# A change to a kernel

A Trainium2 kernel in raw Bass. Each change is traced through the code before it is run; then its result is given, and at the end why.

## The inputs

From the reference program:

~~~python
kernel_name = 'mk_flamingo_gated_d1_seqx_r8_08fc00'
~~~

The reference program's inputs, by name, type and shape:

~~~text
x: float32 [64, 128, 128]
ctx_768: float32 [64, 77, 96]
g_xattn: float32 [1]
g_ffn: float32 [1]
L0_xattn_Wq: float32 [128, 128]
L0_xattn_bq: float32 [128]
L0_xattn_Wk: float32 [96, 128]
L0_xattn_bk: float32 [128]
L0_xattn_Wv: float32 [96, 128]
L0_xattn_bv: float32 [128]
L0_xattn_Wo: float32 [128, 128]
L0_xattn_bo: float32 [128]
L0_ffn_router_w: float32 [32, 128]
L0_ffn_router_bias: float32 [32]
L0_ffn_gate_w: float32 [32, 128, 128]
L0_ffn_up_w: float32 [32, 128, 128]
L0_ffn_down_w: float32 [32, 128, 128]
L0_ffn_sgate_w: float32 [512, 128]
L0_ffn_sup_w: float32 [512, 128]
L0_ffn_sdown_w: float32 [128, 512]
~~~

## The kernel

This version passes the check below. Parts that the changes do not touch are left out, as marked.

~~~python
from contextlib import ExitStack
import concourse.bass as bass
from concourse import mybir
F32 = mybir.dt.float32
BF16 = mybir.dt.bfloat16
U32 = mybir.dt.uint32
I32 = mybir.dt.int32
ALU = mybir.AluOpType
ACT = mybir.ActivationFunctionType
AX_X = mybir.AxisListType.X
B, T, D = 64, 128, 128
NKV, CKV = 77, 96
NH = 16
HD = D // NH
CLAMP = 10000.0
EPS = 1e-5
E, H = 32, 128
TOPK = 4
HS = 512
NS = HS // 128
TOKENS = B * T
CHUNKS = B // 4
EARLY = 2
MID = 8
ROW = D + 2
STRIDE = TOKENS + 128
DUMMY = E * STRIDE
XROWS = DUMMY + 128
TILES = 288
U3 = 18
X_PARTS = (2, 14, 16, 32)
TG = TILES // U3
EAT = 20
TW = EAT + U3 + 2
EHALF = 12
PER = 2
UNIT_AT = (6, 14)
PADS_SP = 16
NOWHERE = 1 << 20
C_ID, C_TRI, C_ONE, C_IOTA, C_EOFF, C_T, C_DEST, C_STEP, C_PADD, C_P, C_MASK, C_IND, C_TIND, C_END = (
    0, 128, 256, 384, 416, 448, 468, 472, 476, 477, 478, 482, 490, 498)
W_Q, W_O, W_R, W_SG, W_SU, W_SD, W_END = 0, 128, 256, 288, 800, 1312, 1824
V_RB, V_BO, V_BQ, V_GX, V_GF, V_END = 0, 32, 160, 161, 162, 163
GH = 4
NG = NH // GH
GK = GH * NKV
CH = GK // 128
TAIL = GK - 128 * CH
FILLS = NG * CH // 4 + 1
GC = GH * HD + GH
GS = 4 * GC
def build(nc, x, ctxT, wkv, wts, vecs, consts, gu, dn, out):
    x_rows = nc.dram_tensor("x_rows", (XROWS, ROW), F32).ap()
    y_rows = nc.dram_tensor("y_rows", (TOKENS * TOPK, D), F32).ap()
    tab_dram = nc.dram_tensor("tab_dram", (TG, TW), I32).ap()
    with ExitStack() as stack:
        def sb(name, shape, dt=F32):
            return stack.enter_context(nc.sbuf_tensor(name, shape, dt))
        def sem(name):
            return stack.enter_context(nc.semaphore(name))
        def sems(name, n=2):
            return [sem(f"{name}{i}") for i in range(n)]
        cst = sb("cst", [128, C_END])
        w = sb("w", [128, W_END])
        vec = sb("vec", [128, V_END])
        wkv_sb = sb("wkv_sb", [CKV + 1, 2 * D])
        w_gu = sb("w_gu", [128, E * 2 * H])
        w_dn = sb("w_dn", [128, E * D])
        x_all = sb("x_all", [128, B * D])
        x2T_all = sb("x2T_all", [128, TOKENS])
# ... lines 71 to 78 left out
        ident = cst[:, C_ID:C_ID + 128]
# ... lines 80 to 135 left out
        tab_sb = sb("tab_sb", [1, TG * TW], I32)
        pad = sb("pad", [128, ROW])
        xin = sb("xin", [128, U3, ROW])
        xT = sb("xT", [128, 2, 128])
        sg = sb("sg", [128, 2, H])
        h = sb("h", [128, 2, H])
        hT = sb("hT", [128, 2, 128])
        y_sb = sb("y_sb", [128, U3, D])
        ssg = sb("ssg", [128, 2, 512])
        hs = sb("hs", [128, 2, 512])
        yld = w_gu[:, 0:16 * TOPK * D].rearrange("p (s q k d) -> p s q k d", s=4, q=4, k=TOPK)
        ps = stack.enter_context(nc.psum_tensor("ps", [128, 8, 512], F32))
        bank = [ps[:, i, :] for i in range(8)]
        ps_p, ps_o, ps_f, ps_b = bank[4:8]
        ps_xT, ps_gu, ps_hT, ps_dn, ps_g, ps_u, ps_y = bank[0], bank[1:3], bank[3], bank[4], bank[5], bank[6], bank[7]
        ov = ps[:, 5:7, :].rearrange("p b n -> p (b n)")[:, 0:NG * GS].rearrange("p (g c) -> p g c", c=GS)
        s_cst, s_w, s_vec, s_wkv, s_moe = sem("s_cst"), sem("s_w"), sem("s_vec"), sem("s_wkv"), sem("s_moe")
        s_x = sems("s_x", 4)
# ... lines 154 to 160 left out
        S = {n: sem(n) for n in names.split()}
# ... lines 162 to 165 left out
        t_step, t_tab, t_store, t_load, t_padded, t_padded2, t_basei = (sem(n) for n in (
            "t_step", "t_tab", "t_store", "t_load", "t_padded", "t_padded2", "t_basei"))
        xin_in, y_sent = sems("xin_in", U3), sems("y_sent", U3)
        xT_p, xT_d, gu_p, sg_d, h_d, hT_p, hT_d, dn_p, y_d = (sems(n, PER) for n in (
            "xT_p", "xT_d", "gu_p", "sg_d", "h_d", "hT_p", "hT_d", "dn_p", "y_d"))
        yld_in, out_sent = sems("yld_in", 4), sems("out_sent")
        sg_p, ssg_d, hs_d, sy_p, take_d, acc_d = (sem(n) for n in ("sg_p", "ssg_d", "hs_d", "sy_p", "take_d", "acc_d"))
        def need(eng, s, count):
            if not isinstance(count, int) or count > 0:
                eng.wait_ge(s, count)
        passed = sem("passed")
        half_d = sem("half_d")
        def need_first(eng, s, count):
            need(eng, s, count)
            if not isinstance(count, int):
                eng.sem_inc(passed, 1)
        def pipeline(eng, step):
            for i in range(-2, 4):
                step(i, i % 2, lambda k, i=i: 0 <= i + k < B)
            with eng.Fori(1, B // 4 - 1) as j:
                for u in range(4):
                    step(4 * j + u, u % 2, lambda k: True)
            for i in range(B - 4, B + 3):
                step(i, i % 2, lambda k, i=i: 0 <= i + k < B)
        def upto(m, u, each, slots=2):
            return each * ((m - u) // slots) if isinstance(m, int) else each // slots * (m - u)
        def counts(eng, j, last=0, dma=False):
            per_body, each = (1, 16) if dma else (U3 // PER, 1)
            return [None] * dma + [each * (per_body * j + k) if isinstance(j, int) else eng.to_reg(each * (per_body * j + k))
                    for k in range(0 if dma else -1, last + 1)]
        def tile_done(eng, places, n, u):
            need(eng, places[u % len(places)], n[u // len(places) + 2])
        def after(ins, places, n, u):
            count = n[u // len(places) + 2]
            return ins._wait_ge(places[u % len(places)], count)
        def bodies(body, fori):
            body(0, 0, 0, first=True)
            body(1, 0, 1)
            with fori(1, MID - 1) as c:
                body(2 * c, c, 0)
                body(2 * c + 1, c, 1)
            body(TG - 2, MID - 1, 0)
            body(TG - 1, MID - 1, 1, last=True)
        def numbers(eng, numbers_sb, at, n, top):
            return nc.values_load_multi_w_load_instructions(
                numbers_sb[0:1, bass.ds(at, n)], engines=[eng.engine], min_val=0, max_val=top,
                skip_runtime_bounds_check_because="the table is computed within its bounds")[1]
        block = stack.enter_context(nc.Block())
        @block.sync
        def _(sp):
            xv = x.rearrange("b t d -> t b d")
            def load_x(q):
                first, n = sum(X_PARTS[:q]), X_PARTS[q]
                sp.dma_start(x_all[:, first * D:(first + n) * D].rearrange("p (b d) -> p b d", d=D),
                             xv[:, first:first + n, :]).then_inc(s_x[q], 16)
            def load_ctx(m, u):
                sp.dma_start(ctx_sb[:, u, :], ctxT[:, bass.ds(m * NKV, NKV)]).then_inc(ctx_in[u], 16)
            load_x(0)
            sp.dma_start(vec[:, :], vecs).then_inc(s_vec, 16)
# ... lines 225 to 232 left out
            half = E * H
            later = {0: lambda: load_x(2),
                     1: lambda: load_x(3),
                     2: lambda: sp.dma_start(w_gu[:, 0:half], gu[:, 0:half]).then_inc(s_moe, 16),
                     3: lambda: sp.dma_start(w_gu[:, half:], gu[:, half:]).then_inc(s_moe, 16),
                     B - 4: lambda: sp.dma_start(w[:, W_SG:], wts[:, W_SG:]).then_inc(s_moe, 16),
                     B - 3: lambda: sp.dma_start(w_dn[:, :], dn).then_inc(s_moe, 16)}
            def step(i, u, has):
                if has(2) and not (isinstance(i, int) and i < 0):
                    need(sp, kv_p, i + 1)
                    load_ctx(i + 2, u)
                if isinstance(i, int) and i in later:
                    later[i]()
            pipeline(sp, step)
            sp.wait_ge(t_basei, 1)
            def paddings(e):
                for first in numbers(sp, basei, 4 * e, 4, XROWS - 128):
                    sp.dma_start(x_rows[bass.ds(first, 128), :], pad[:, :]).then_inc(t_padded, 16)
            with sp.Fori(0, 2) as e:
                paddings(e)
            sp.wait_ge(t_tab, 2)
            sp.dma_start(tab_dram, tab[0:TG, :]).then_inc(t_store, 16)
            with sp.Fori(2, PADS_SP // 4) as e:
                paddings(e)
            sp.wait_ge(t_store, 16)
            sp.dma_start(tab_sb[:, :], tab_dram.rearrange("(o n) k -> o (n k)", o=1)).then_inc(t_load, 16)
            sp.wait_ge(t_load, 16)
            sp.wait_ge(t_padded, 16 * (PADS_SP + 1))
            sp.wait_ge(t_padded2, 16 * (E - PADS_SP))
            for u in range(2):
                sp.wait_ge(sent[u], 64 * (B // 2))
            def load_tiles(j):
                firsts = numbers(sp, tab_sb, j * TW, U3, XROWS - 128)
                for u in range(U3):
                    need(sp, y_sent[u], 16 * j)
                    sp.dma_start(xin[:, u, :], x_rows[bass.ds(firsts[u], 128), :]).then_inc(xin_in[u], 16)
            load_tiles(0)
            with sp.Fori(1, TG) as j:
                load_tiles(j)
            for u in range(U3):
                sp.wait_ge(y_sent[u], 16 * TG)
            yv = y_rows.rearrange("(t p k) d -> p t (k d)", p=T, k=TOPK)
            outv = out.rearrange("b t d -> t b d")
            def load_y(c, v):
                if c >= 4:
                    sp.wait_ge(acc_d, c - 3)
                sp.dma_start(yld[:, v, :, :, :].rearrange("p q k d -> p q (k d)"),
                             yv[:, 4 * c:4 * c + 4, :]).then_inc(yld_in[v], 16)
            def store(c, v):
                sp.wait_ge(acc_d, c + 1)
                sp.dma_start(outv[:, 4 * c:4 * c + 4, :],
                             x_all[:, 4 * c * D:4 * (c + 1) * D].rearrange("p (q d) -> p q d", d=D)).then_inc(
                                 out_sent[v], 16)
# ... lines 286 to 291 left out
            for v in range(2):
                sp.wait_ge(out_sent[v], 16 * (CHUNKS // 2))
        @block.gpsimd
        def _(pool):
            pool.wait_ge(s_cst, 16)
            nc.gpsimd.tensor_copy(dest[:, 1, :], cst[:, C_DEST:C_DEST + TOPK]).then_inc(s_dest0, 1)
            nc.gpsimd.memset(pad[:, :], 0.0).then_inc(s_pad, 1)
            pool.wait_ge(s_pad, 1)
            nc.gpsimd.tensor_copy(pad[:, D:D + 1].bitcast(U32), cst[:, C_PADD:C_PADD + 1]).then_inc(s_pad, 2)
            pool.wait_ge(s_b2g, 1)
            pool.wait_ge(s_dest0, 1)
            def step(i, u, has):
                o = 1 - u
                if isinstance(i, int) and i in (-2, 0, 3):
                    for q in {-2: (0,), 0: (1,), 3: (2, 3)}[i]:
                        pool.wait_ge(s_x[q], 16)
                if has(0):
                    need_first(pool, xn_d, i + 1)
                    xi = x_all[:, bass.ds(i * D, D)]
                    nc.gpsimd.tensor_tensor(xi, xi, bias2[:, :], ALU.add).then_inc(xb_d, 1)
                if has(2):
                    m = i + 2
                    need(pool, rs1_d, m + 1)
                    need(pool, xnT_p, m - 1)
                    need_first(pool, xn_d, m)
                    nc.gpsimd.tensor_tensor(xc[:, :], x_all[:, bass.ds(m * D, D)],
                                            mv1[:, u, 0:1].broadcast_to([128, D]), ALU.subtract).then_inc(xc_d, 1)
                    need(pool, xc_d, m + 1)
                    nc.gpsimd.tensor_tensor(xn[:, u, :], xc[:, :], rs1[:, u:u + 1].broadcast_to([128, D]),
                                            ALU.mult).then_inc(xn_d, 1)
                if has(-3):
                    m, v = i - 3, o
                    need(pool, pos_d, m + 1)
                    nc.gpsimd.tensor_tensor(prod[:, :, :], onehot[:, :, :],
                                            pos[:, :].unsqueeze(1).broadcast_to([128, TOPK, E]),
                                            ALU.mult).then_inc(prod_d, 1)
                    need(pool, sent[v], upto(m, v, 64))
                    need_first(pool, dest_d, m)
                    nc.gpsimd.tensor_copy(payload[:, v, :, D:D + 1].rearrange("p k o -> p (k o)").bitcast(U32),
                                          dest[:, 1 - v, :]).then_inc(pidx_d, 1)
                    need(pool, pidx_d, m + 1)
                    nc.gpsimd.tensor_tensor(dest[:, v, :], dest[:, 1 - v, :], cst[:, C_STEP:C_STEP + TOPK],
                                            ALU.add).then_inc(dest_d, 1)
                    need_first(pool, slot_d, m + 1)
                    for k in range(TOPK):
                        nc.gpsimd.indirect_dma_start(
                            x_rows, bass.IndirectOffsetOnAxis(ap=slot[:, v, k:k + 1], axis=0),
                            payload[:, v, k, :], None).then_inc(sent[v], 16)
            pipeline(pool, step)
            def scatter(n, u):
                if u % 2 == 0:
                    need_first(pool, y_d[(u + 1) % PER], n[(u + 1) // PER + 2])
                nc.gpsimd.indirect_dma_start(
                    y_rows, bass.IndirectOffsetOnAxis(ap=xin[:, u, D:D + 1].bitcast(U32), axis=0), y_sb[:, u, :], None,
                    bounds_check=TOKENS * TOPK - 1, oob_is_err=False).then_inc(y_sent[u], 16)
            with pool.Fori(0, TG) as j:
                n = counts(pool, j, U3 // PER)
                for u in range(U3):
                    scatter(n, u)
        @block.scalar
        def _(act):
# ... lines 353 to 359 left out
            def step(i, u, has):
                o = 1 - u
                def relu(n):
                    p = prob[:, u, 2 * n:2 * n + 2, 0:128 * CH]
                    need(act, diff_d, 2 * i + n + 1)
                    nc.scalar.activation(p, p, ACT.Relu, scale=-1.0).then_inc(relu_d, 1)
                def relu_tails():
                    need(act, diff_d, 2 * i)
                    need(act, pt_p, FILLS * (i - 1))
                    nc.scalar.activation(ptail[:, o, :, 0:TAIL], prob[:, o, :, 128 * CH:GK], ACT.Relu,
                                         scale=-1.0).then_inc(relu_d, 1)
                def fill(f):
                    n = 4 if f < FILLS - 1 else NG // 2
                    need(act, pt_p, FILLS * (i - 1) + f + 1)
                    need(act, pv_p, FILLS * (i - 2) + f + 1)
                    nc.scalar.activation(pT[:, f, 0:n, :].rearrange("p a b -> p (a b)"), ps_p[:, 0:n * T], ACT.Exp,
                                         scale=-1.0).then_inc(pt_d, 1)
# ... lines 377 to 431 left out
                if has(-2):
                    need(act, x2T_p, i - 1)
                    need(act, lg_p, i - 2)
                    nc.scalar.copy(x2T[:, :], ps_b[:, 0:T]).then_inc(x2T_d, 1)
                    nc.scalar.copy(x2T_all[:, bass.ds((i - 2) * T, T)], ps_b[:, 0:T]).then_inc(x2Ta_d, 1)
            pipeline(act, step)
            nc.scalar.preload_act_table(ACT.Silu)
            def ssilu(n, u):
                need(act, sg_p, 2 * n + 1)
                need(act, hs_d, n - 1)
                nc.scalar.activation(ssg[:, u % 2, :], bank[u % 2][:, :], ACT.Silu).then_inc(ssg_d, 1)
            act.wait_ge(t_basei, 1)
            for n in range(4 * EARLY):
                if n % 2 == 0:
                    firsts = numbers(act, basei, PADS_SP + 2 * n, 4, XROWS - 128)
                for first in firsts[2 * (n % 2):2 * (n % 2) + 2]:
                    act.dma_start(x_rows[bass.ds(first, 128), :], pad[:, :]).then_inc(t_padded2, 16)
                ssilu(n, n % 4)
            def evac(n, u):
                tile_done(act, xT_p, n, u)
                nc.scalar.copy(xT[:, u % 2, :], ps_xT[:, 0:128]).then_inc(xT_d[u % PER], 1)
            def silu(n, u):
                tile_done(act, gu_p, n, u)
                nc.scalar.activation(sg[:, u % 2, :], ps_gu[u % 2][:, 0:H], ACT.Silu).then_inc(sg_d[u % PER], 1)
            def h_turned(n, u):
                tile_done(act, hT_p, n, u)
                nc.scalar.copy(hT[:, u % 2, :], ps_hT[:, 0:128]).then_inc(hT_d[u % PER], 1)
            def mixed_silu(j, k):
                unit = 4 * (EARLY + j) + k
                need(act, sg_p, 2 * unit + 1)
                need(act, hs_d, unit - 1)
                nc.scalar.activation(ssg[:, k % 2, :], ps_g[:, :], ACT.Silu).then_inc(ssg_d, 1)
            def body(j, c, half, first=False, last=False):
                n = counts(act, j, U3 // PER + 1)
                for u in range(U3):
                    silu(n, u)
                    if not (first and u == 0):
                        h_turned(n, u - 1)
                    if not (last and u >= U3 - 2):
                        evac(n, u + 2)
                    if u in UNIT_AT:
                        mixed_silu(c, 2 * half + UNIT_AT.index(u))
            for u in range(2):
                evac(counts(act, 0, 1), u)
            bodies(body, act.Fori)
            h_turned(counts(act, TG - 1, U3 // PER), U3 - 1)
            with act.Fori(EARLY + MID, CHUNKS) as j:
                for u in range(4):
                    ssilu(4 * j + u, u)
        @block.vector
        def _(dve):
            nc.vector.memset(ptail[:, :, :, :], 0.0).then_inc(s_zero, 1)
# ... lines 484 to 500 left out
            dve.wait_ge(s_tg, 1)
            nc.vector.tensor_scalar(bias2[:, :], vec[:, V_BO:V_BO + D], tg[:, 0:1], None, ALU.mult).then_inc(s_b2g, 1)
            dve.wait_ge(s_base0, 1)
            mask = cst[:, C_MASK:C_MASK + GH].unsqueeze(1).unsqueeze(3).broadcast_to([128, 2, GH, NKV])
            def step(i, u, has):
# ... lines 506 to 514 left out
                if has(2):
                    m = i + 2
                    nc.vector.bn_stats(st1[:, u, :], x_all[:, bass.ds(m * D, D)]).then_inc(st1_d, 1)
                if has(-2):
                    need(dve, rden_d, i - 1)
# ... lines 520 to 529 left out
                def maxima(n):
                    need(dve, s_p, 2 * i + n + 1)
                    nc.vector.reduce_max(mx[:, 2 * GH * n:2 * GH * (n + 1)].rearrange("p (g a) -> p g a", a=GH),
                                         ps[:, 2 * n:2 * n + 2, 0:GK].rearrange("p g (a k) -> p g a k", k=NKV),
                                         AX_X).then_inc(mx_d, 1)
# ... lines 535 to 571 left out
                def difference(n):
                    nc.vector.scalar_tensor_tensor(
                        out=prob[:, u, 2 * n:2 * n + 2, :].rearrange("p g (a k) -> p g a k", a=GH),
                        in0=ps[:, 2 * n:2 * n + 2, 0:GK].rearrange("p g (a k) -> p g a k", k=NKV), scalar=-CLAMP,
                        in1=mxc[:, 2 * GH * n:2 * GH * (n + 1)].rearrange("p (g a) -> p g a", a=GH).unsqueeze(
                            3).broadcast_to([128, 2, GH, NKV]),
                        op0=ALU.max, op1=ALU.subtract).then_inc(diff_d, 1)
# ... lines 579 to 621 left out
            def shared_hidden(n, u):
                need(dve, ssg_d, n + 1)
                need(dve, sg_p, 2 * n + 2)
                need(dve, sy_p, 4 * (n - 1))
                nc.vector.tensor_tensor(hs[:, u % 2, :], ssg[:, u % 2, :], bank[2 + u % 2][:, :],
                                        ALU.mult).then_inc(hs_d, 1)
            def take(c):
                for q in range(4):
                    xq = x_all[:, bass.ds((4 * c + q) * D, D)]
                    need(dve, sy_p, 16 * c + 12 + q + 1)
                    nc.vector.scalar_tensor_tensor(out=xq, in0=bank[4 + q][:, 0:D], scalar=tg[:, 1:2], in1=xq,
                                                   op0=ALU.mult, op1=ALU.add).then_inc(take_d, 1)
            steps = [0]
            def link(ins):
                steps[0] += 1
                ins.then_inc(t_step, 1)
                dve.wait_ge(t_step, steps[0])
# ... lines 639 to 655 left out
            link(nc.vector.reduce_sum(et[:, :], past[:, :, :], AX_X))
            nc.vector.tensor_scalar(tab[:, EAT:TW], et[:, :], float(E - 1), None, ALU.min).then_inc(t_tab, 1)
            shared_hidden(0, 0)
            half = [128, U3, E]
# ... lines 660 to 673 left out
            take(EARLY - 1)
            def hidden(n, u):
                tile_done(dve, sg_d, n, u)
                nc.vector.tensor_tensor(h[:, u % 2, :], sg[:, u % 2, :], ps_gu[u % 2][:, H:2 * H],
                                        ALU.mult).then_inc(h_d[u % PER], 1)
            def result(n, u):
                tile_done(dve, dn_p, n, u)
                nc.vector.tensor_scalar(y_sb[:, u % U3, :], ps_dn[:, 0:D], xin[:, u % U3, D + 1:ROW], None,
                                        ALU.mult).then_inc(y_d[u % PER], 1)
            def mixed_hidden(j, k):
                unit = 4 * (EARLY + j) + k
                need(dve, ssg_d, unit + 1)
                need(dve, sg_p, 2 * unit + 2)
                need(dve, sy_p, 4 * (unit - 1))
                nc.vector.tensor_tensor(hs[:, k % 2, :], ssg[:, k % 2, :], ps_u[:, :], ALU.mult).then_inc(hs_d, 1)
            def mixed_take(j):
                c = EARLY + j
                xs = x_all[:, bass.ds(c * 4 * D, 4 * D)]
                need(dve, sy_p, 16 * c + 16)
                nc.vector.scalar_tensor_tensor(out=xs, in0=ps_y[:, :], scalar=tg[:, 1:2], in1=xs,
                                               op0=ALU.mult, op1=ALU.add).then_inc(take_d, 4)
            def body(j, c, half, first=False, last=False):
                n = counts(dve, j, U3 // PER)
                for u in range(U3):
                    hidden(n, u)
                    if not (first and u < 2):
                        result(n, u - 2)
                    if u - 2 in UNIT_AT:
                        mixed_hidden(c, 2 * half + UNIT_AT.index(u - 2))
                if half:
                    mixed_take(c)
            bodies(body, dve.Fori)
            for u in range(2):
                result(counts(dve, TG), u - 2)
            def combine(c):
                dve.wait_ge(yld_in[c % 4], 16 * (c // 4 + 1))
                dve.wait_ge(take_d, 4 * (c + 1))
                xs = x_all[:, 4 * c * D:4 * (c + 1) * D].rearrange("p (q d) -> p q d", d=D)
                two, one = yld[:, c % 4, :, 0:2, :], yld[:, c % 4, :, 0, :]
                nc.vector.tensor_tensor(two, two, yld[:, c % 4, :, 2:4, :], ALU.add).then_inc(half_d, 1)
                dve.wait_ge(half_d, 2 * c + 1)
                nc.vector.tensor_tensor(one, one, yld[:, c % 4, :, 1, :], ALU.add).then_inc(half_d, 1)
                dve.wait_ge(half_d, 2 * c + 2)
                nc.vector.tensor_tensor(xs, xs, one, ALU.add).then_inc(acc_d, 1)
            late = EARLY + MID
            ready = 0
            for n in range(4 * late, B):
                shared_hidden(n, n % 4)
                if n % 4 == 0 and n > 4 * late:
                    take(n // 4 - 1)
                if n >= 4 * late + 4 and ready < n // 4:
                    combine(ready)
                    ready += 1
            take(CHUNKS - 1)
            for c in range(ready, CHUNKS):
                combine(c)
        @block.tensor
        def _(pe):
# ... lines 732 to 772 left out
                def keys_values():
                    if has(1):
                        m = i + 1
                        need(pe, ctx_in[o], upto(m, o, 16) + 16)
                        need(pe, vt_d, m)
                        for n in range(2):
                            r = nc.tensor.matmul(ps_f[:, n * NKV:(n + 1) * NKV], wkv_sb[:, n * D:(n + 1) * D], ctx_sb[:, o, :],
                                                 start=True, stop=True)
                        r.then_inc(kv_p, 1)
# ... lines 782 to 846 left out
            pipeline(pe, step)
            def shared_up(c, n, u):
                need(pe, ssg_d, n - 1)
                need(pe, hs_d, n - 1)
                for which, (at, bk) in enumerate(((W_SG, u % 2), (W_SU, 2 + u % 2))):
                    nc.tensor.matmul(bank[bk][:, :], w[:, at + 128 * u:at + 128 * (u + 1)],
                                     x2T_all[:, bass.ds(c * 512, 512)], start=True, stop=True).then_inc(sg_p, 1)
            def shared_down(n, u):
                need(pe, hs_d, n + 1)
                for q in range(4):
                    if u == 0:
                        need(pe, take_d, n - 4 + q + 1)
                    nc.tensor.matmul(bank[4 + q][:, 0:D], hs[:, u % 2, q * 128:(q + 1) * 128],
                                     w[:, W_SD + 128 * u:W_SD + 128 * (u + 1)], start=u == 0,
                                     stop=u == NS - 1).then_inc(sy_p, 1)
            pe.wait_ge(s_moe, 64)
            pe.wait_ge(base_d, B)
            pe.wait_ge(x2Ta_d, B)
            shared_up(0, 0, 0)
# ... lines 866 to 868 left out
            shared_down(4 * EARLY - 1, 3)
            pe.wait_ge(take_d, 4 * EARLY)
            pe.wait_ge(t_load, 16)
            def turn_x(n16, n, u):
                if u > 0:
                    tile_done(pe, xT_d, n, u - 1)
                after(nc.tensor.transpose(ps_xT[:, 0:128], xin[:, u % U3, 0:D], ident),
                      xin_in, n16, u).then_inc(xT_p[u % PER], 1)
            def gate_up(n, u, e):
                after(nc.tensor.matmul(ps_gu[u % 2][:, 0:2 * H], xT[:, u % 2, :], w_gu[:, bass.ds(e * (2 * H), 2 * H)],
                                       start=True, stop=True), xT_d, n, u).then_inc(gu_p[u % PER], 1)
            def turn_h(n, u):
                after(nc.tensor.transpose(ps_hT[:, 0:128], h[:, u % 2, :], ident),
                      h_d, n, u).then_inc(hT_p[u % PER], 1)
            def down(n, u, e):
                tile_done(pe, y_d, n, u - 1)
                after(nc.tensor.matmul(ps_dn[:, 0:D], hT[:, u % 2, :], w_dn[:, bass.ds(e * D, D)], start=True,
                                       stop=True), hT_d, n, u).then_inc(dn_p[u % PER], 1)
            def units(j, k):
                unit = 4 * (EARLY + j) + k
                return unit if isinstance(unit, int) else pe.to_reg(unit)
            def mixed_gate(j, k):
                unit = units(j, k)
                nc.tensor.matmul(ps_g[:, :], w[:, W_SG + 128 * k:W_SG + 128 * (k + 1)],
                                 x2T_all[:, bass.ds((EARLY + j) * 512, 512)], start=True,
                                 stop=True)._wait_ge(ssg_d, unit).then_inc(sg_p, 1)
            def mixed_up(j, k):
                unit = units(j, k)
                nc.tensor.matmul(ps_u[:, :], w[:, W_SU + 128 * k:W_SU + 128 * (k + 1)],
                                 x2T_all[:, bass.ds((EARLY + j) * 512, 512)], start=True,
                                 stop=True)._wait_ge(hs_d, unit).then_inc(sg_p, 1)
            def mixed_down(j, k):
                unit = 4 * (EARLY + j) + k
                need(pe, hs_d, unit + 1)
                if k == 0:
                    need(pe, take_d, unit)
                for q in range(4):
                    nc.tensor.matmul(ps_y[:, q * D:(q + 1) * D], hs[:, k % 2, q * 128:(q + 1) * 128],
                                     w[:, W_SD + 128 * k:W_SD + 128 * (k + 1)], start=k == 0 and q == 0,
                                     stop=k == NS - 1 and q == 3).then_inc(sy_p, 1)
            def body(j, c, half, first=False, last=False):
                es = numbers(pe, tab_sb, j * TW + EAT, EHALF, E - 1)
                n, n16 = counts(pe, j, U3 // PER + 1), counts(pe, j, 2, dma=True)
                for u in range(U3):
                    gate_up(n, u, es[u + 2])
                    if u in UNIT_AT:
                        mixed_gate(c, 2 * half + UNIT_AT.index(u))
                    if u - 1 in UNIT_AT:
                        mixed_up(c, 2 * half + UNIT_AT.index(u - 1))
                    if not (first and u < 2):
                        down(n, u - 2, es[u])
                    if not (first and u == 0):
                        turn_h(n, u - 1)
                    if not (last and u >= U3 - 2):
                        turn_x(n16, n, u + 2)
                    if u - 3 in UNIT_AT:
                        mixed_down(c, 2 * half + UNIT_AT.index(u - 3))
                    if u == EHALF - 3:
                        es = es + numbers(pe, tab_sb, j * TW + EAT + EHALF, U3 + 2 - EHALF, E - 1)
                if last:
                    n = counts(pe, j, U3 // PER)
                    down(n, U3 - 2, es[U3])
                    turn_h(n, U3 - 1)
                    down(n, U3 - 1, es[U3 + 1])
            for u in range(2):
                turn_x(counts(pe, 0, 1, dma=True), counts(pe, 0, 1), u)
            bodies(body, pe.Fori)
            for u in range(PER):
                pe.wait_ge(y_d[u], TILES // PER)
            pe.wait_ge(take_d, 4 * (EARLY + MID))
            first = 4 * (EARLY + MID)
            shared_up(EARLY + MID, first, 0)
            for n in range(first + 1, B):
                shared_up(n // 4, n, n % 4)
                shared_down(n - 1, (n - 1) % 4)
            shared_down(B - 1, 3)
def kernel(**inp):
    import numpy as np
    import concourse.bacc as bacc
    from concourse.bass_utils import run_bass_kernel_spmd as run
    def arr(name):
        return np.asarray(inp[name])
    def rep(v):
        return np.broadcast_to(v, (128, v.size))
    p = np.arange(128)
    f = np.float32
    consts = np.zeros((128, C_END), f)
    consts[:, C_ID:C_ID + 128] = np.eye(128, dtype=f)
    consts[:, C_TRI:C_TRI + 128] = (p[:, None] < p[None, :])
    consts[:, C_ONE:C_ONE + 128] = 1
    consts[:, C_IOTA:C_IOTA + E] = np.arange(E)
    consts[:, C_EOFF:C_EOFF + E] = np.arange(E) * STRIDE
    consts[:, C_T:C_T + U3 + 2] = U3 * p[:, None] + np.arange(-2, U3)
    consts[:, C_DEST:C_DEST + TOPK] = p[:, None] * TOPK + np.arange(TOPK)
    consts[:, C_STEP:C_STEP + TOPK] = T * TOPK
    consts[:, C_PADD] = NOWHERE
    consts[:, C_P] = p
    consts[:, C_MASK:C_MASK + GH] = (p[:, None] // HD % GH == np.arange(GH))
    row = p[:, None] + 128 * np.arange(CH)
    consts[:, C_IND:C_IND + CH * GH] = (row[:, :, None] // NKV == np.arange(GH)).reshape(128, -1)
    for m in range(2):
        head = (128 * CH + np.arange(TAIL)) // NKV
        consts[64 * m:64 * m + TAIL, C_TIND + m * GH:C_TIND + (m + 1) * GH] = head[:, None] == np.arange(GH)
    sd = arr("L0_ffn_sdown_w").T.reshape(NS, 128, D).transpose(1, 0, 2).reshape(128, HS)
    wts = np.concatenate([arr("L0_xattn_Wq"), arr("L0_xattn_Wo"), arr("L0_ffn_router_w").T,
                          arr("L0_ffn_sgate_w").T, arr("L0_ffn_sup_w").T, sd], axis=1)
    vecs = np.concatenate([rep(arr("L0_ffn_router_bias")), rep(arr("L0_xattn_bo")),
                           arr("L0_xattn_bq")[:, None], rep(arr("g_xattn")), rep(arr("g_ffn"))], axis=1)
    ctxT = np.ones((CKV + 1, B * NKV), f)
    ctxT[:CKV] = arr("ctx_768").transpose(2, 0, 1).reshape(CKV, B * NKV)
    wkv = np.concatenate([np.concatenate([arr("L0_xattn_W" + c), arr("L0_xattn_b" + c)[None, :]]) for c in "kv"],
                         axis=1)
    gu = np.concatenate([arr("L0_ffn_gate_w"), arr("L0_ffn_up_w")], axis=1).transpose(2, 0, 1).reshape(D, E * 2 * H)
    dn = arr("L0_ffn_down_w").transpose(2, 0, 1).reshape(H, E * D)
    ins = {
        "x": arr("x"),
        "ctxT": ctxT, "wkv": wkv,
        "wts": wts, "vecs": vecs, "consts": consts, "gu": gu, "dn": dn,
    }
    ins = {k: np.ascontiguousarray(v) for k, v in ins.items()}
    nc = bacc.Bacc("TRN2", target_bir_lowering=False, num_devices=1)
    aps = [nc.dram_tensor(f"in_{k}", v.shape, mybir.dt.from_np(v.dtype), kind="ExternalInput").ap()
           for k, v in ins.items()]
    out = nc.dram_tensor("out", (B, T, D), F32, kind="ExternalOutput").ap()
    build(nc, *aps, out)
    r = run(nc, [{f"in_{k}": v for k, v in ins.items()}], core_ids=[0])
    return r.results[0]["out"]
~~~

## The check

Each version is built for the chip and then run in the instruction-level simulator with its race detector on. The run must end, and the outputs must be finite and agree with the reference within bounds. A version can fail by a data race, a semaphore race, a deadlock, NaN or inf, wrong values, a read of memory that it has not written, or a refusal by the build. The simulator fills memory that was never written with NaN and refuses most reads of bytes that still belong to an earlier tile.

## Change 1, to the kernel above

~~~diff
--- before.py
+++ after.py
@@ -21,7 +21,7 @@
 TOKENS = B * T
 CHUNKS = B // 4
 EARLY = 2
-MID = 8
+MID = 14
 ROW = D + 2
 STRIDE = TOKENS + 128
 DUMMY = E * STRIDE
@@ -34,7 +34,7 @@
 TW = EAT + U3 + 2
 EHALF = 12
 PER = 2
-UNIT_AT = (6, 14)
+UNIT_AT = (1, 5, 9, 13)
 PADS_SP = 16
 NOWHERE = 1 << 20
 C_ID, C_TRI, C_ONE, C_IOTA, C_EOFF, C_T, C_DEST, C_STEP, C_PADD, C_P, C_MASK, C_IND, C_TIND, C_END = (
@@ -64,7 +64,8 @@
         w = sb("w", [128, W_END])
         vec = sb("vec", [128, V_END])
         wkv_sb = sb("wkv_sb", [CKV + 1, 2 * D])
-        w_gu = sb("w_gu", [128, E * 2 * H])
+        moe = sb("moe", [128, 16 * TOPK * D])
+        w_t = moe[:, 0:U3 * 2 * H].rearrange("p (u c) -> p u c", u=U3)
         w_dn = sb("w_dn", [128, E * D])
         x_all = sb("x_all", [128, B * D])
         x2T_all = sb("x2T_all", [128, TOKENS])
@@ -138,16 +139,15 @@
         xin = sb("xin", [128, U3, ROW])
         xT = sb("xT", [128, 2, 128])
         sg = sb("sg", [128, 2, H])
-        h = sb("h", [128, 2, H])
         hT = sb("hT", [128, 2, 128])
         y_sb = sb("y_sb", [128, U3, D])
         ssg = sb("ssg", [128, 2, 512])
         hs = sb("hs", [128, 2, 512])
-        yld = w_gu[:, 0:16 * TOPK * D].rearrange("p (s q k d) -> p s q k d", s=4, q=4, k=TOPK)
+        yld = moe[:, :].rearrange("p (s q k d) -> p s q k d", s=4, q=4, k=TOPK)
         ps = stack.enter_context(nc.psum_tensor("ps", [128, 8, 512], F32))
         bank = [ps[:, i, :] for i in range(8)]
         ps_p, ps_o, ps_f, ps_b = bank[4:8]
-        ps_xT, ps_gu, ps_hT, ps_dn, ps_g, ps_u, ps_y = bank[0], bank[1:3], bank[3], bank[4], bank[5], bank[6], bank[7]
+        ps_xT, ps_gu, ps_dn, ps_g, ps_u, ps_y = (bank[0], bank[3]), bank[1:3], bank[4], bank[5], bank[6], bank[7]
         ov = ps[:, 5:7, :].rearrange("p b n -> p (b n)")[:, 0:NG * GS].rearrange("p (g c) -> p g c", c=GS)
         s_cst, s_w, s_vec, s_wkv, s_moe = sem("s_cst"), sem("s_w"), sem("s_vec"), sem("s_wkv"), sem("s_moe")
         s_x = sems("s_x", 4)
@@ -166,8 +166,8 @@
         t_step, t_tab, t_store, t_load, t_padded, t_padded2, t_basei = (sem(n) for n in (
             "t_step", "t_tab", "t_store", "t_load", "t_padded", "t_padded2", "t_basei"))
         xin_in, y_sent = sems("xin_in", U3), sems("y_sent", U3)
-        xT_p, xT_d, gu_p, sg_d, h_d, hT_p, hT_d, dn_p, y_d = (sems(n, PER) for n in (
-            "xT_p", "xT_d", "gu_p", "sg_d", "h_d", "hT_p", "hT_d", "dn_p", "y_d"))
+        xT_p, xT_d, gu_p, sg_d, hT_d, dn_p, y_d = (sems(n, PER) for n in (
+            "xT_p", "xT_d", "gu_p", "sg_d", "hT_d", "dn_p", "y_d"))
         yld_in, out_sent = sems("yld_in", 4), sems("out_sent")
         sg_p, ssg_d, hs_d, sy_p, take_d, acc_d = (sem(n) for n in ("sg_p", "ssg_d", "hs_d", "sy_p", "take_d", "acc_d"))
         def need(eng, s, count):
@@ -190,7 +190,7 @@
         def upto(m, u, each, slots=2):
             return each * ((m - u) // slots) if isinstance(m, int) else each // slots * (m - u)
         def counts(eng, j, last=0, dma=False):
-            per_body, each = (1, 16) if dma else (U3 // PER, 1)
+            per_body, each = (1, 32) if dma else (U3 // PER, 1)
             return [None] * dma + [each * (per_body * j + k) if isinstance(j, int) else eng.to_reg(each * (per_body * j + k))
                     for k in range(0 if dma else -1, last + 1)]
         def tile_done(eng, places, n, u):
@@ -199,13 +199,10 @@
             count = n[u // len(places) + 2]
             return ins._wait_ge(places[u % len(places)], count)
         def bodies(body, fori):
-            body(0, 0, 0, first=True)
-            body(1, 0, 1)
-            with fori(1, MID - 1) as c:
-                body(2 * c, c, 0)
-                body(2 * c + 1, c, 1)
-            body(TG - 2, MID - 1, 0)
-            body(TG - 1, MID - 1, 1, last=True)
+            body(0, first=True)
+            with fori(1, MID + 1) as j:
+                body(j, mixed=True)
+            body(TG - 1, last=True)
         def numbers(eng, numbers_sb, at, n, top):
             return nc.values_load_multi_w_load_instructions(
                 numbers_sb[0:1, bass.ds(at, n)], engines=[eng.engine], min_val=0, max_val=top,
@@ -233,8 +230,6 @@
             half = E * H
             later = {0: lambda: load_x(2),
                      1: lambda: load_x(3),
-                     2: lambda: sp.dma_start(w_gu[:, 0:half], gu[:, 0:half]).then_inc(s_moe, 16),
-                     3: lambda: sp.dma_start(w_gu[:, half:], gu[:, half:]).then_inc(s_moe, 16),
                      B - 4: lambda: sp.dma_start(w[:, W_SG:], wts[:, W_SG:]).then_inc(s_moe, 16),
                      B - 3: lambda: sp.dma_start(w_dn[:, :], dn).then_inc(s_moe, 16)}
             def step(i, u, has):
@@ -263,8 +258,10 @@
                 sp.wait_ge(sent[u], 64 * (B // 2))
             def load_tiles(j):
                 firsts = numbers(sp, tab_sb, j * TW, U3, XROWS - 128)
+                es = numbers(sp, tab_sb, j * TW + EAT, U3 + 2, E - 1)
                 for u in range(U3):
                     need(sp, y_sent[u], 16 * j)
+                    sp.dma_start(w_t[:, u, :], gu[:, bass.ds(es[u + 2] * (2 * H), 2 * H)]).then_inc(xin_in[u], 16)
                     sp.dma_start(xin[:, u, :], x_rows[bass.ds(firsts[u], 128), :]).then_inc(xin_in[u], 16)
             load_tiles(0)
             with sp.Fori(1, TG) as j:
@@ -449,35 +446,26 @@
                 ssilu(n, n % 4)
             def evac(n, u):
                 tile_done(act, xT_p, n, u)
-                nc.scalar.copy(xT[:, u % 2, :], ps_xT[:, 0:128]).then_inc(xT_d[u % PER], 1)
+                nc.scalar.copy(xT[:, u % 2, :], ps_xT[u % 2][:, 0:128]).then_inc(xT_d[u % PER], 1)
             def silu(n, u):
                 tile_done(act, gu_p, n, u)
                 nc.scalar.activation(sg[:, u % 2, :], ps_gu[u % 2][:, 0:H], ACT.Silu).then_inc(sg_d[u % PER], 1)
-            def h_turned(n, u):
-                tile_done(act, hT_p, n, u)
-                nc.scalar.copy(hT[:, u % 2, :], ps_hT[:, 0:128]).then_inc(hT_d[u % PER], 1)
             def mixed_silu(j, k):
-                unit = 4 * (EARLY + j) + k
+                unit = 4 * (EARLY + j - 1) + k
                 need(act, sg_p, 2 * unit + 1)
                 need(act, hs_d, unit - 1)
                 nc.scalar.activation(ssg[:, k % 2, :], ps_g[:, :], ACT.Silu).then_inc(ssg_d, 1)
-            def body(j, c, half, first=False, last=False):
+            def body(j, first=False, last=False, mixed=False):
                 n = counts(act, j, U3 // PER + 1)
                 for u in range(U3):
                     silu(n, u)
-                    if not (first and u == 0):
-                        h_turned(n, u - 1)
                     if not (last and u >= U3 - 2):
                         evac(n, u + 2)
-                    if u in UNIT_AT:
-                        mixed_silu(c, 2 * half + UNIT_AT.index(u))
+                    if mixed and u in UNIT_AT:
+                        mixed_silu(j, UNIT_AT.index(u))
             for u in range(2):
                 evac(counts(act, 0, 1), u)
             bodies(body, act.Fori)
-            h_turned(counts(act, TG - 1, U3 // PER), U3 - 1)
-            with act.Fori(EARLY + MID, CHUNKS) as j:
-                for u in range(4):
-                    ssilu(4 * j + u, u)
         @block.vector
         def _(dve):
             nc.vector.memset(ptail[:, :, :, :], 0.0).then_inc(s_zero, 1)
@@ -674,34 +662,34 @@
             take(EARLY - 1)
             def hidden(n, u):
                 tile_done(dve, sg_d, n, u)
-                nc.vector.tensor_tensor(h[:, u % 2, :], sg[:, u % 2, :], ps_gu[u % 2][:, H:2 * H],
-                                        ALU.mult).then_inc(h_d[u % PER], 1)
+                nc.vector.tensor_tensor(hT[:, u % 2, :], sg[:, u % 2, :], ps_gu[u % 2][:, H:2 * H],
+                                        ALU.mult).then_inc(hT_d[u % PER], 1)
             def result(n, u):
                 tile_done(dve, dn_p, n, u)
                 nc.vector.tensor_scalar(y_sb[:, u % U3, :], ps_dn[:, 0:D], xin[:, u % U3, D + 1:ROW], None,
                                         ALU.mult).then_inc(y_d[u % PER], 1)
             def mixed_hidden(j, k):
-                unit = 4 * (EARLY + j) + k
+                unit = 4 * (EARLY + j - 1) + k
                 need(dve, ssg_d, unit + 1)
                 need(dve, sg_p, 2 * unit + 2)
                 need(dve, sy_p, 4 * (unit - 1))
                 nc.vector.tensor_tensor(hs[:, k % 2, :], ssg[:, k % 2, :], ps_u[:, :], ALU.mult).then_inc(hs_d, 1)
             def mixed_take(j):
-                c = EARLY + j
+                c = EARLY + j - 1
                 xs = x_all[:, bass.ds(c * 4 * D, 4 * D)]
                 need(dve, sy_p, 16 * c + 16)
                 nc.vector.scalar_tensor_tensor(out=xs, in0=ps_y[:, :], scalar=tg[:, 1:2], in1=xs,
                                                op0=ALU.mult, op1=ALU.add).then_inc(take_d, 4)
-            def body(j, c, half, first=False, last=False):
+            def body(j, first=False, last=False, mixed=False):
                 n = counts(dve, j, U3 // PER)
                 for u in range(U3):
-                    hidden(n, u)
                     if not (first and u < 2):
                         result(n, u - 2)
-                    if u - 2 in UNIT_AT:
-                        mixed_hidden(c, 2 * half + UNIT_AT.index(u - 2))
-                if half:
-                    mixed_take(c)
+                    hidden(n, u)
+                    if mixed and u - 2 in UNIT_AT:
+                        mixed_hidden(j, UNIT_AT.index(u - 2))
+                if mixed:
+                    mixed_take(j)
             bodies(body, dve.Fori)
             for u in range(2):
                 result(counts(dve, TG), u - 2)
@@ -715,17 +703,7 @@
                 nc.vector.tensor_tensor(one, one, yld[:, c % 4, :, 1, :], ALU.add).then_inc(half_d, 1)
                 dve.wait_ge(half_d, 2 * c + 2)
                 nc.vector.tensor_tensor(xs, xs, one, ALU.add).then_inc(acc_d, 1)
-            late = EARLY + MID
-            ready = 0
-            for n in range(4 * late, B):
-                shared_hidden(n, n % 4)
-                if n % 4 == 0 and n > 4 * late:
-                    take(n // 4 - 1)
-                if n >= 4 * late + 4 and ready < n // 4:
-                    combine(ready)
-                    ready += 1
-            take(CHUNKS - 1)
-            for c in range(ready, CHUNKS):
+            for c in range(CHUNKS):
                 combine(c)
         @block.tensor
         def _(pe):
@@ -859,7 +837,7 @@
                     nc.tensor.matmul(bank[4 + q][:, 0:D], hs[:, u % 2, q * 128:(q + 1) * 128],
                                      w[:, W_SD + 128 * u:W_SD + 128 * (u + 1)], start=u == 0,
                                      stop=u == NS - 1).then_inc(sy_p, 1)
-            pe.wait_ge(s_moe, 64)
+            pe.wait_ge(s_moe, 32)
             pe.wait_ge(base_d, B)
             pe.wait_ge(x2Ta_d, B)
             shared_up(0, 0, 0)
@@ -870,35 +848,34 @@
             pe.wait_ge(take_d, 4 * EARLY)
             pe.wait_ge(t_load, 16)
             def turn_x(n16, n, u):
-                if u > 0:
-                    tile_done(pe, xT_d, n, u - 1)
-                after(nc.tensor.transpose(ps_xT[:, 0:128], xin[:, u % U3, 0:D], ident),
+                if u > 1:
+                    tile_done(pe, xT_d, n, u - 2)
+                after(nc.tensor.transpose(ps_xT[u % 2][:, 0:128], xin[:, u % U3, 0:D], ident),
                       xin_in, n16, u).then_inc(xT_p[u % PER], 1)
-            def gate_up(n, u, e):
-                after(nc.tensor.matmul(ps_gu[u % 2][:, 0:2 * H], xT[:, u % 2, :], w_gu[:, bass.ds(e * (2 * H), 2 * H)],
-                                       start=True, stop=True), xT_d, n, u).then_inc(gu_p[u % PER], 1)
-            def turn_h(n, u):
-                after(nc.tensor.transpose(ps_hT[:, 0:128], h[:, u % 2, :], ident),
-                      h_d, n, u).then_inc(hT_p[u % PER], 1)
+            def gate_up(n, u):
+                after(nc.tensor.matmul(ps_gu[u % 2][:, 0:H], w_t[:, u % U3, 0:H], xT[:, u % 2, :],
+                                       start=True, stop=True), xT_d, n, u)
+                nc.tensor.matmul(ps_gu[u % 2][:, H:2 * H], w_t[:, u % U3, H:2 * H], xT[:, u % 2, :],
+                                 start=True, stop=True).then_inc(gu_p[u % PER], 1)
             def down(n, u, e):
                 tile_done(pe, y_d, n, u - 1)
                 after(nc.tensor.matmul(ps_dn[:, 0:D], hT[:, u % 2, :], w_dn[:, bass.ds(e * D, D)], start=True,
                                        stop=True), hT_d, n, u).then_inc(dn_p[u % PER], 1)
             def units(j, k):
-                unit = 4 * (EARLY + j) + k
+                unit = 4 * (EARLY + j - 1) + k
                 return unit if isinstance(unit, int) else pe.to_reg(unit)
             def mixed_gate(j, k):
                 unit = units(j, k)
                 nc.tensor.matmul(ps_g[:, :], w[:, W_SG + 128 * k:W_SG + 128 * (k + 1)],
-                                 x2T_all[:, bass.ds((EARLY + j) * 512, 512)], start=True,
+                                 x2T_all[:, bass.ds((EARLY + j - 1) * 512, 512)], start=True,
                                  stop=True)._wait_ge(ssg_d, unit).then_inc(sg_p, 1)
             def mixed_up(j, k):
                 unit = units(j, k)
                 nc.tensor.matmul(ps_u[:, :], w[:, W_SU + 128 * k:W_SU + 128 * (k + 1)],
-                                 x2T_all[:, bass.ds((EARLY + j) * 512, 512)], start=True,
+                                 x2T_all[:, bass.ds((EARLY + j - 1) * 512, 512)], start=True,
                                  stop=True)._wait_ge(hs_d, unit).then_inc(sg_p, 1)
             def mixed_down(j, k):
-                unit = 4 * (EARLY + j) + k
+                unit = 4 * (EARLY + j - 1) + k
                 need(pe, hs_d, unit + 1)
                 if k == 0:
                     need(pe, take_d, unit)
@@ -906,42 +883,30 @@
                     nc.tensor.matmul(ps_y[:, q * D:(q + 1) * D], hs[:, k % 2, q * 128:(q + 1) * 128],
                                      w[:, W_SD + 128 * k:W_SD + 128 * (k + 1)], start=k == 0 and q == 0,
                                      stop=k == NS - 1 and q == 3).then_inc(sy_p, 1)
-            def body(j, c, half, first=False, last=False):
+            def body(j, first=False, last=False, mixed=False):
                 es = numbers(pe, tab_sb, j * TW + EAT, EHALF, E - 1)
                 n, n16 = counts(pe, j, U3 // PER + 1), counts(pe, j, 2, dma=True)
                 for u in range(U3):
-                    gate_up(n, u, es[u + 2])
-                    if u in UNIT_AT:
-                        mixed_gate(c, 2 * half + UNIT_AT.index(u))
-                    if u - 1 in UNIT_AT:
-                        mixed_up(c, 2 * half + UNIT_AT.index(u - 1))
                     if not (first and u < 2):
                         down(n, u - 2, es[u])
-                    if not (first and u == 0):
-                        turn_h(n, u - 1)
+                    gate_up(n, u)
+                    if mixed and u in UNIT_AT:
+                        mixed_gate(j, UNIT_AT.index(u))
+                    if mixed and u - 1 in UNIT_AT:
+                        mixed_up(j, UNIT_AT.index(u - 1))
                     if not (last and u >= U3 - 2):
                         turn_x(n16, n, u + 2)
-                    if u - 3 in UNIT_AT:
-                        mixed_down(c, 2 * half + UNIT_AT.index(u - 3))
+                    if mixed and u - 3 in UNIT_AT:
+                        mixed_down(j, UNIT_AT.index(u - 3))
                     if u == EHALF - 3:
                         es = es + numbers(pe, tab_sb, j * TW + EAT + EHALF, U3 + 2 - EHALF, E - 1)
                 if last:
                     n = counts(pe, j, U3 // PER)
                     down(n, U3 - 2, es[U3])
-                    turn_h(n, U3 - 1)
                     down(n, U3 - 1, es[U3 + 1])
             for u in range(2):
                 turn_x(counts(pe, 0, 1, dma=True), counts(pe, 0, 1), u)
             bodies(body, pe.Fori)
-            for u in range(PER):
-                pe.wait_ge(y_d[u], TILES // PER)
-            pe.wait_ge(take_d, 4 * (EARLY + MID))
-            first = 4 * (EARLY + MID)
-            shared_up(EARLY + MID, first, 0)
-            for n in range(first + 1, B):
-                shared_up(n // 4, n, n % 4)
-                shared_down(n - 1, (n - 1) % 4)
-            shared_down(B - 1, 3)
 def kernel(**inp):
     import numpy as np
     import concourse.bacc as bacc
~~~

### Trace

1. The diff, hunk by hunk.
- `MID` 8→14; `UNIT_AT` becomes (1, 5, 9, 13).
- `w_gu` is replaced by `moe` [128, 8192]; `w_t` views its first 4608 columns, `yld` all of it; `h` goes.
- `ps_xT` becomes (bank 0, bank 3); `ps_hT`, `h_d`, `hT_p` go.
- `counts`: 32 per DMA body; `bodies`: body 0, loop 1..14 mixed, body 15.
- Sync: the `w_gu` loads go; `load_tiles` adds 20 register loads and a `w_t` DMA on `xin_in[u]`.
- Scalar: `evac` reads `ps_xT[u % 2]`; `h_turned` and the late `ssilu` loop go; units shift by one.
- Vector: `hidden` writes `hT`, `result` moves first, late shared work goes.
- Tensor: `s_moe` 32, `gate_up` becomes two matmuls with swapped operands, `down` moves first, the tail goes.

2. Count indexing. `n[i] = 9j + i − 1` and `tile_done` reads `n[u//2 + 2] = 9j + u//2 + 1`, so it means "tile t = 18j + u finished". For j=1, u=−2 this is 9 on place 0, tile 16. The list lengths are unchanged, and the largest index (11, for `evac(n, 19)`) fits 12 entries.

3. `xin_in`. `n16 = [None, 32j, 32(j+1), 32(j+2)]`; slot u waits 32(j+1), and u = 18, 19 wait 32(j+2). Can later increments meet the wait? The next pair on slot u is issued only after `need(sp, y_sent[u], 16 * j)`, whose scatter follows that tile's transpose. Each threshold is therefore the full total in flight: 32, 256 at j=7, 512 at j=15.

4. Read of `w_t[:, u]`. `gate_up` has no DMA wait of its own, but its first matmul waits `xT_d` of tile t, which follows `evac`, `xT_p`, and the transpose that waited for both DMAs. The second matmul follows it; the Trainium skill, "PSUM — Partial Sum Buffer", states that matmuls start and complete in program order. Overwrite: `y_sent[u] >= 16j` ← scatter ← `y_d` ← `dn_p` ← `hT_d` ← `sg_d` ← `gu_p`, incremented by the second matmul. Both readers of the slot are done by then.

5. Values. The output is `lhsT.T @ rhs` with `w_t` [d, h] and `xT` [d, token], giving [h, token]. The product is hT, as `down` needs. `gu` holds gate in 0:128 and up in 128:256 per expert, matching the two slices. `es[u + 2]` at `j * TW + EAT` is the entry that the old `gate_up` used, clamped to E−1, and Sync reads it after `sp.wait_ge(t_load, 16)`. The second `start=True` clears bank bits, not data, and nothing accumulates, so the gate half survives.

6. Reuse of `ps_gu[u % 2]`. Is `hidden(t−2)` finished before `gate_up(t)`? `down(n, u - 2)` now precedes it, with `after(..., hT_d, n, u)`. `hidden(t−2)` waited `sg_d`, so `silu(t−2)` is finished too. Tiles 0 and 1 have no earlier tile; the shared use of banks 1 and 2 ends with `pe.wait_ge(take_d, 4 * EARLY)`. `silu` waits `gu_p`, which fires after both halves, so no reader overlaps a write to the bank.

7. `hT[:, u % 2]` overwrite. `hidden(t)` must follow `down(t−2)`. The line before it, `result(n, u - 2)`, waits `dn_p` of t−2, and `sg_d(t)` also follows `gu_p(t)`, issued behind `down(t−2)`. Ordered twice.

8. `sg[:, u % 2]` overwrite. The removed `h_turned` waits go, yet `silu(t)` waits `gu_p(t)`, behind `down(t−2)`, which waited `hT_d(t−2)`: the reader has finished.

9. `xT` and `ps_xT`. `turn_x(t)` waits `xT_d(t−2)`, the last reader of its bank. Tiles 0 and 1 skip the wait and write different banks; bank 3 was last read by `shared_hidden`, covered by the `take_d` chain. In bodies `u + 2 > 1` always holds. `evac(t+2)` overwrites `xT` read by `gate_up(t)`; it waits `xT_p(t+2)`, issued after `gate_up(t)`, and stands behind `silu(t)`'s wait.

10. `ps_dn`. `down(t)` waits `y_d(t−1)`. For t=0, u−1 = −1 gives `n[1] = 0`, skipped; bank 4's earlier reader is `take`. At the end `down(16)` and `down(17)` use indices up to 10 of 11. Vector supplies `result(15)` in body 15 and tiles 286, 287 afterwards; `hidden(17)` needs only `gate_up(17)`. No cycle closes here.

11. Mixed units. j = 1..14 gives chunks 2..15, units 8..63; with the early 8 units that is all 64. Gate falls at u = 1, 5, 9, 13, up at 2, 6, 10, 14, hidden at 3, 7, 11, 15, down at 4, 8, 12, 16.
- Gate(8) waits `ssg_d >= 8`, met by the early `ssilu`; `mixed_silu` waits `sg_p >= 17`.
- Up(8) waits `hs_d >= 8`; up(9) at u=6 waits 9, from Vector at u=3.
- `mixed_hidden(9)` needs `sy_p >= 32`, long met; hidden(10) needs 36, from down(8) at u=4.
- `mixed_down` with k=0 for unit 12 waits `take_d >= 12` at u=4 of body 2; `mixed_take(1)` ends Vector's body 1 and needs `sy_p >= 48`, from u=16 of body 1.
- Vector's step u needs Tensor's step u only, and Tensor's step u needs Vector's steps up to u−1.
- `ssg[k % 2]` overwrite is held by `hs_d >= unit − 1`, `ps_g` by `ssg_d >= unit`.
Final `take_d` = 8 + 56 = 64 = 4·16, as `combine(15)` asks.

12. Slot recycling. Could Tensor wait on a load that waits on Tensor? `turn_x(18)` at u=16 needs slot 0 of the next body, which needs `y_sent[0]`. Scatter 0 waits `y_d(1)`, produced at u=3. For slot 16, loaded for body j+1, the scatter waits `y_d(17)`, produced at u=1 of body j+1, while Tensor needs it at u=14. The slack is ample.

13. `yld` over `w_t`. `load_y` follows `sp.wait_ge(y_sent[u], 16 * TG)` for all u, so every `w_t` read and write is finished. `yld` spans 4·4·4·128 = 8192 columns, the size of `moe`. The loop calling `load_y` and `store` is left out; `combine` runs in order with unchanged waits.

14. `s_moe`. Two DMAs remain, 32 is their total. Space: `moe` equals `w_gu` (32·256 = 8192 columns), and `h` is freed.

15. Build. Sync now holds 18 + 20 loaded values, two unused, plus address expressions per DMA. Tensor splits its 20 values at `EHALF` 12, which suggests a register limit; the Trainium skill does not say how many registers a sequencer has. The single call asks for 20 values where the largest printed call is 18. The new DMA source is contiguous 1 KiB per partition at a register offset. Each matmul output fits one bank.

16. Weighing. No race, cycle or value fault follows from the printed lines. The riskiest new access is the `w_t` read in `gate_up`, closed by `after(nc.tensor.transpose(...), xin_in, n16, u)` with the threshold of 32. The open point is register pressure on Sync (38 values), which the printed code cannot settle and which would show as a refusal. The forecast is a pass, with a refusal by the build a close second.

Verdict before the run: it passes the check (chance of passing: 57 in 100).

### Result

The version passed the check. It also gave the right result on a Trainium2 chip.

## Why change 1 passed

A near version failed with a data race:

~~~text
PsumBankConflict: PSUM bank conflict (core 0): Activation READ(ps) and the earlier PE WRITE(ps) both use PSUM bank 1, partitions 0-31, and nothing orders them: the earlier instruction is PE instruction #2868 and engine Activation is only synchronized with PE instructions through #2867.
Prior Instruction I-4921 :  PE Matmult out=[dt.float32@ps_set+640:[[4096, 128], [1, 128]]] in=[dt.float32@xT_set:[[256, 128], [1, 128]], dt.float32@moe_set+128:[[8192, 128], [1, 128]]] start_tensor_calc=True stop_tensor_calc=True tile_size=(128, 128) tile_position=(0, 0)  update:S[up_p0]++1
[cut]
~~~

From that version to this one:

~~~diff
--- before.py
+++ after.py
@@ -167,6 +167,6 @@
             "t_step", "t_tab", "t_store", "t_load", "t_padded", "t_padded2", "t_basei"))
         xin_in, y_sent = sems("xin_in", U3), sems("y_sent", U3)
-        xT_p, xT_d, gate_p, up_p, sg_d, hT_d, dn_p, y_d = (sems(n, PER) for n in (
-            "xT_p", "xT_d", "gate_p", "up_p", "sg_d", "hT_d", "dn_p", "y_d"))
+        xT_p, xT_d, gu_p, sg_d, hT_d, dn_p, y_d = (sems(n, PER) for n in (
+            "xT_p", "xT_d", "gu_p", "sg_d", "hT_d", "dn_p", "y_d"))
         yld_in, out_sent = sems("yld_in", 4), sems("out_sent")
         sg_p, ssg_d, hs_d, sy_p, take_d, acc_d = (sem(n) for n in ("sg_p", "ssg_d", "hs_d", "sy_p", "take_d", "acc_d"))
@@ -449,5 +449,5 @@
                 nc.scalar.copy(xT[:, u % 2, :], ps_xT[u % 2][:, 0:128]).then_inc(xT_d[u % PER], 1)
             def silu(n, u):
-                tile_done(act, gate_p, n, u)
+                tile_done(act, gu_p, n, u)
                 nc.scalar.activation(sg[:, u % 2, :], ps_gu[u % 2][:, 0:H], ACT.Silu).then_inc(sg_d[u % PER], 1)
             def mixed_silu(j, k):
@@ -663,5 +663,4 @@
             def hidden(n, u):
                 tile_done(dve, sg_d, n, u)
-                tile_done(dve, up_p, n, u)
                 nc.vector.tensor_tensor(hT[:, u % 2, :], sg[:, u % 2, :], ps_gu[u % 2][:, H:2 * H],
                                         ALU.mult).then_inc(hT_d[u % PER], 1)
@@ -856,7 +855,7 @@
             def gate_up(n, u):
                 after(nc.tensor.matmul(ps_gu[u % 2][:, 0:H], w_t[:, u % U3, 0:H], xT[:, u % 2, :],
-                                       start=True, stop=True), xT_d, n, u).then_inc(gate_p[u % PER], 1)
+                                       start=True, stop=True), xT_d, n, u)
                 nc.tensor.matmul(ps_gu[u % 2][:, H:2 * H], w_t[:, u % U3, H:2 * H], xT[:, u % 2, :],
-                                 start=True, stop=True).then_inc(up_p[u % PER], 1)
+                                 start=True, stop=True).then_inc(gu_p[u % PER], 1)
             def down(n, u, e):
                 tile_done(pe, y_d, n, u - 1)
~~~

The most fragile place is the new `gate_up`, where two matmuls write the same bank `ps_gu[u % 2]`: gate into columns `0:H`, up into `H:2 * H`. `silu` reads only the gate half. The Trainium skill, "PSUM — Partial Sum Buffer", states the deciding rule: two engines on one bank and quadrant collide even at different columns, so the guard goes by bank and not by address.

The passing version puts the one increment on the second matmul, `start=True, stop=True).then_inc(gu_p[u % PER], 1)`, and `silu` waits with `tile_done(act, gu_p, n, u)`. The same page states that matmuls complete in program order, so both writes are finished before Scalar reads. `hidden` waits on `sg_d`, which follows that read.

In the near version `silu` waited on `gate_p`, raised by the first matmul. The message names the pair: an Activation read of bank 1 against PE instruction #2868, which carries `update:S[up_p0]++1`, while Activation is synchronized only through #2867. The read is likely that of `silu`. Message and skill page agree. By that page the overlap on a chip raises an error and can give wrong reads; the near version on a chip is not run.

Before the change a single matmul wrote `0:2 * H` and raised `gu_p`, so no second write existed.

The trace in hindsight. Step 6 decided it: "`silu` waits `gu_p`, which fires after both halves, so no reader overlaps a write to the bank", the line the near version lacked.

The result settles the doubt of step 15: Sync's 18 + 20 = 38 loaded values build and run, so that doubt was weighed too heavily, and the register limit inferred from `EHALF` was a guess. Step 13 rested on the left-out loop around `load_y` and `store`. Steps 6, 9 and 11 leaned on the early shared phase, partly left out, for the `take_d`, `hs_d` and `sy_p` counts. Step 16 named the `w_t` read as riskiest; the near version points at the shared bank.

To carry over. When one matmul is split into two that write different columns of one PSUM bank, check that every reader of either half is ordered against both writes, after the last of the two or between them with the second matmul waiting for the reader: here both readers come after the last write, `silu` by a wait on the increment attached to it, and `hidden` by a wait on `sg_d`, which follows that wait. Disjoint columns do not separate two engines within a bank and quadrant.
